# A change to a kernel

A Trainium2 kernel in Tile. Each change is traced through the code before it is run; then its result is given, and at the end why.

## The reference

~~~python
import numpy as np
import jax
import jax.numpy as jnp
def _softmax(x, axis=-1):
    return jax.nn.softmax(x, axis=axis)
def _gelu(x):
    return jax.nn.gelu(x, approximate=True)
def _silu(x):
    return jax.nn.silu(x)
def _sigmoid(x):
    return jax.nn.sigmoid(x)
def _layernorm(x, axis=-1, eps=1e-5):
    m = jnp.mean(x, axis=axis, keepdims=True)
    v = jnp.var(x, axis=axis, keepdims=True)
    return (x - m) / jnp.sqrt(v + eps)
def _scatter_add(tgt, idx, src, axis=0):
    return tgt.at[idx].add(src)
def _segment_sum(src, seg, n):
    return jax.ops.segment_sum(src, seg, n)
kernel_name = 'mk_rec_standalone_d1_rec_9f20fc'
def setup_inputs(seed: int = 0):
    np.random.seed(seed)
    _w = jnp.asarray
    def _rec_inputs():
        import jax
        import jax.numpy as jnp
        _rk = jax.random.key(seed)
        r_sparse_embedding = -9.29491e-06 + 0.100016 * jax.random.normal(jax.random.fold_in(_rk, 1), (1024, 39, 64), jnp.float32)
        return r_sparse_embedding
    r_sparse_embedding = _rec_inputs()
    def _L0_rec_setup():
        import jax, jax.numpy as jnp
        import numpy as np
        B, F, E = (2048, 39, 64)
        HID = [64, 64, 64]
        def _cin_layer(Xk, X0, W, b):
            O = W.shape[0]
            Hk, Fdim = (Xk.shape[1], X0.shape[1])
            Wr = W.reshape(O, Hk, Fdim)
            return jnp.einsum('bhe,bfe,ohf->boe', Xk, X0, Wr) + b[None, :, None]
        key = jax.random.key(seed)
        ks = jax.random.split(key, 10)
        x = jax.random.normal(ks[0], (B, F, E), dtype=jnp.float32) * 0.1
        in0, in12 = (F * F, F * HID[0])
        W0 = jax.random.normal(ks[1], (HID[0], in0), dtype=jnp.float32) * 0.02
        b0 = jnp.zeros((HID[0],), dtype=jnp.float32)
        W1 = jax.random.normal(ks[2], (HID[1], in12), dtype=jnp.float32) * 0.02
        b1 = jnp.zeros((HID[1],), dtype=jnp.float32)
        W2 = jax.random.normal(ks[3], (HID[2], in12), dtype=jnp.float32) * 0.02
        b2 = jnp.zeros((HID[2],), dtype=jnp.float32)
        fc_w = jax.random.normal(ks[4], (1, sum(HID)), dtype=jnp.float32) * 0.05
        fc_b = jnp.zeros((1,), dtype=jnp.float32)
        return {'sparse_embedding': x, 'W0': W0, 'b0': b0, 'W1': W1, 'b1': b1, 'W2': W2, 'b2': b2, 'fc_w': fc_w, 'fc_b': fc_b}
    _L0_rec_all = _L0_rec_setup()
    _L0_rec_in = {k: v for k, v in _L0_rec_all.items() if k in ('W0', 'b0', 'W1', 'b1', 'W2', 'b2', 'fc_w', 'fc_b', )}
    del _L0_rec_all
    return {
        "r_sparse_embedding": r_sparse_embedding,
        "L0_rec_W0": _L0_rec_in["W0"],
        "L0_rec_b0": _L0_rec_in["b0"],
        "L0_rec_W1": _L0_rec_in["W1"],
        "L0_rec_b1": _L0_rec_in["b1"],
        "L0_rec_W2": _L0_rec_in["W2"],
        "L0_rec_b2": _L0_rec_in["b2"],
        "L0_rec_fc_w": _L0_rec_in["fc_w"],
        "L0_rec_fc_b": _L0_rec_in["fc_b"],
    }
def reference(r_sparse_embedding, L0_rec_W0, L0_rec_b0, L0_rec_W1, L0_rec_b1, L0_rec_W2, L0_rec_b2, L0_rec_fc_w, L0_rec_fc_b):
    import jax
    import jax.numpy as jnp
    def _L0_rec_ref(sparse_embedding, W0, b0, W1, b1, W2, b2, fc_w, fc_b):
        import jax, jax.numpy as jnp
        import numpy as np
        B, F, E = (2048, 39, 64)
        HID = [64, 64, 64]
        def _cin_layer(Xk, X0, W, b):
            O = W.shape[0]
            Hk, Fdim = (Xk.shape[1], X0.shape[1])
            Wr = W.reshape(O, Hk, Fdim)
            return jnp.einsum('bhe,bfe,ohf->boe', Xk, X0, Wr) + b[None, :, None]
        X0 = sparse_embedding
        Xk = X0
        outs = []
        for W, b in ((W0, b0), (W1, b1), (W2, b2)):
            Xk = _cin_layer(Xk, X0, W, b)
            outs.append(Xk.sum(axis=-1))
        cin_output = jnp.concatenate(outs, axis=-1)
        return cin_output @ fc_w.T + fc_b
    y = _L0_rec_ref(r_sparse_embedding, L0_rec_W0, L0_rec_b0, L0_rec_W1, L0_rec_b1, L0_rec_W2, L0_rec_b2, L0_rec_fc_w, L0_rec_fc_b)
    return y
~~~

## The kernel

This version passes the check below. Parts that the changes do not touch are left out, as marked.

~~~python
from contextlib import ExitStack
import concourse.bass as bass
import concourse.tile as tile
from concourse import mybir
from concourse._compat import with_exitstack
F32 = mybir.dt.float32
I32 = mybir.dt.int32
AF = mybir.ActivationFunctionType
ALU = mybir.AluOpType
AX = mybir.AxisListType
B, F, E, H = 1024, 39, 64, 64
FH = F * H
FT = F + 1
NG = 3
K = NG * F
NX = 128 - K
NT = 5
STEP = (0, 2, 2, 3, 1)
BASE = (0, 35, 11, 1, 17)
OFFSET = (0, 1, 3, 2, -1)
ONLY = 9
PAIRS = ((0, 1), (0, 2), (3, 1), (3, 2), (0, 4), (3, 4))
NPAIR = len(PAIRS)
SQUARE = 32
NCHUNK = NPAIR + 2
MM = 512
SUB = 1024
BLK = 2048
NA = 10
NQ = NA // 2
NW = 3
NF = F // NW
BB = BLK // E
SB = SUB // E
NBLK = B // BB
NTAB = 3
NY = 3
TILES = 4
ROWS = 128 // TILES
NPART = NBLK // 2
WHOLE = (0, 1, NPART - 1)
SHIFT = (0, 1, 2, 3, 7, 11, 15, 19)
NK, NG5 = 4, 5
REST = F - ROWS
LEFT = len(SHIFT)
RIGHT = LEFT + 1
NSLOT = RIGHT + NG5
ODD = NK * NG5 + NK
LINEAR = ODD + 1
NTURN = (LINEAR + TILES) // TILES
YB = B // 4
U_STEPS = ((10, -29), (20, -8), (23, -2), (25, -36), (28, 32))
V_STEPS = ((0, -3), (20, 6), (25, 33), (28, -35), (31, -39))
def label(i, row):
    if row < K:
        return (row % F + BASE[i] + STEP[i] * (row // F)) % F
    e = row - K
    if i == NT - 1 and e < ONLY:
        return F
    return 3 * e + (e >= ONLY) + (e > ONLY) + OFFSET[i]
def small_labels(r):
    u = 4 + r + 2 * min(r, 23) + sum(by for at, by in U_STEPS if r >= at)
    return u, u + sum(by for at, by in V_STEPS if r >= at)
# ... lines 64 to 70 left out
    runs = []
# ... lines 72 to 90 left out
RUNS = [
    split([(label(i, row), label(k, row)) for row in range(128)], _taken) for i, k in PAIRS
]
RUNS.append(split([small_labels(r) for r in range(SQUARE)], _taken))
RUNS.append(split([(small_labels(r)[0], F) for r in range(SQUARE)], _taken))
# ... lines 96 to 98 left out
def cin_kernel(ctx: ExitStack, tc: tile.TileContext, x, w0t, b0, w1, b1, w2, b2, fc_w, fc_b, out):
    nc = tc.nc
    PSUM = bass.MemoryType.PSUM
    DRAM = bass.MemoryType.DRAM
    const = ctx.enter_context(tc.tile_pool(name="const", bufs=1))
    dram = ctx.enter_context(tc.tile_pool(name="dram", bufs=1, space=DRAM))
    prods = ctx.enter_context(tc.tile_pool(name="prods", bufs=4))
    psum = ctx.enter_context(tc.tile_pool(name="psum", bufs=8, space=PSUM))
    ctx.enter_context(tc.manual_schedule())
    xv = x.rearrange("b f e -> f b e")
    xd = [dram.tile([2 * FT, BLK], F32, name=f"xd{k}") for k in range(NTAB)]
    xh = [dram.tile([F, SUB], F32, name=f"xh{k}") for k in range(2)]
    def bank(name):
        return psum.tile([128, MM], F32, name=name, tag="po")
    def load(n, engine=nc.sync):
        first = n % 2 * FT
        engine.dma_start(
            xd[n // 2 % NTAB][first : first + F].rearrange("f (b e) -> f b e", e=E),
            xv[:, n * BB : (n + 1) * BB, :],
        )
    def gather_rows(dst, table, k):
        nc.gpsimd.indirect_dma_start(
            dst, None, table, bass.IndirectOffsetOnAxis(ap=lists[:, k : k + 1], axis=0)
        )
    def tiles_of(n):
        return rt[(n + (n // 2 == NPART - 1)) % 2]
    def roll(n, tiles=range(NT)):
        for i in tiles:
            k = n % 2 * NT + i
            gather_rows(tiles_of(n)[:, i], xd[n // 2 % NTAB][: FT if k < NT else 2 * FT], k)
    def roll_small(n):
        table = xd[n // 2 % NTAB].rearrange("f (t c) -> (f t) c", c=SUB)
        for k, dst in enumerate((ut, vt)):
            gather_rows(dst[n // 2 % 2], table, 2 * NT + k)
    wa = const.tile([128, NCHUNK, 3 * H], F32, name="wa")
    columns = const.tile([128, 3], F32, name="columns")
    v2 = const.tile([128, 128], F32, name="v2")
    v2v = v2.rearrange("p (low s b) -> p low s b", s=2, b=32)
    twice = const.tile([128, H, 2], F32, name="twice")
    b2s = const.tile([H, 1], F32, name="b2s")
    b1s = const.tile([128, 1], F32, name="b1s")
    b0s = const.tile([128, 1], F32, name="b0s")
    fc0s = columns[:, 1:2]
    fcb = const.tile([NY * 32, 1], F32, name="fcb")
    wfin = const.tile([H + F, 1], F32, name="wfin")
    kfin = const.tile([NY * 32, 1], F32, name="kfin")
    lists = const.tile([128, 2 * NT + 2], I32, name="lists")
    seat = const.tile([128, 1], F32, name="seat")
    place = const.tile([128, 1], I32, name="place")
    narrow = const.tile([128, NSLOT], I32, name="narrow")
    rt = [const.tile([128, NT, BLK], F32, name=f"r{k}") for k in range(2)]
    ut = [const.tile([128, SUB], F32, name=f"u{k}") for k in range(2)]
    vt = [const.tile([128, SUB], F32, name=f"v{k}") for k in range(2)]
    ones = const.tile([16, 2, 128], F32, name="ones")
    ones1 = const.tile([16, 2, 128], F32, name="ones1")
    both = const.tile([128, F * FT], F32, name="both")
    pairs = const.tile([128, NCHUNK, 128], F32, name="pairs")
    unit = const.tile([128, 128], F32, name="unit")
    def product(n, c, cols=slice(0, BLK), p=None):
        if p is None:
            p = prods.tile([128, BLK], F32, name="p", tag="p")
        if c < NPAIR:
            i, k = PAIRS[c]
            r = tiles_of(n)
            nc.vector.tensor_tensor(p[:, cols], r[:, i, cols], r[:, k, cols], ALU.mult)
        else:
            nc.vector.tensor_tensor(p[:, 0:SUB], ut[n // 2 % 2], vt[n // 2 % 2], ALU.mult)
        return p
    prep = tc.tile_pool(name="prep", bufs=1)
    with prep as prep:
        w2s = prep.tile([128, FH // 2], F32, name="w2s")
        w1s = prep.tile([128, FH // 2], F32, name="w1s")
        w0s = prep.tile([NW * F, NF * H], F32, name="w0s")
        flat = prep.tile([128, 4, NA, 32], F32, name="flat")
        fcrow = prep.tile([1, 3 * H], F32, name="fcrow")
        fcrow2 = prep.tile([1, 2, H, 2], F32, name="fcrow2")
        fc2 = prep.tile([128, H], F32, name="fc2")
        warm = prep.tile([1, 1], F32, name="warm")
        apart = prep.tile([128, 128], I32, name="apart")
        shifts = prep.tile([128, 3, NT], F32, name="shifts")
        steps_at = prep.tile([128, 2, 5], F32, name="steps_at")
        steps_by = prep.tile([128, 2, 5], F32, name="steps_by")
        lane = prep.tile([128, 1], I32, name="lane")
        parity = prep.tile([128, 2], I32, name="parity")
        mask = prep.tile([128, 2], F32, name="mask")
        nc.vector.memset(ones, 1.0)
        nc.vector.memset(fc2, 0.0)
        nc.vector.memset(v2, 0.0)
        nc.vector.memset(warm, 0.0)
        nc.vector.memset(wfin[0:H], 1.0)
        nc.sync.dma_start(fcrow, fc_w)
        def load_half(k):
            nc.scalar.dma_start(
                xh[k].rearrange("f (b e) -> b f e", e=E), x[k * SB : (k + 1) * SB]
            )
# ... lines 194 to 197 left out
        load_half(1)
        nc.gpsimd.iota(place, pattern=[[0, 1]], base=0, channel_multiplier=1)
        nc.gpsimd.iota(apart, pattern=[[1, 128]], base=0, channel_multiplier=-1)
        nc.scalar.copy(warm, warm)
        nc.scalar.copy(
            pairs.rearrange("p c n -> p (c n)"),
            nc.const_aps.tensor(0.0, (128, NCHUNK * 128), F32),
        )
        pv = [bank("pv") for _ in range(2)]
# ... lines 207 to 209 left out
        small = bank("small")
        def spin(n=1, cols=MM // 2):
            for _ in range(n):
                nc.tensor.matmul(
                    idle[:, 0:cols],
                    nc.const_aps.tensor(1.0, (128, 128), F32),
                    nc.const_aps.tensor(1.0, (128, cols), F32),
                    start=True,
                    stop=True,
                )
        spin(3)
        spin(1, MM // 4)
        tmp = prep.tile([128, 16], F32, name="tmp")
        wide = prep.tile([128, 5, NT], F32, name="wide")
        fields_of = prep.tile([128, NT], F32, name="fields_of")
        used = [0]
        def new():
            used[0] += 1
            return tmp[:, used[0] - 1 : used[0]]
        def step(x, at, by, out=None):
            out = new() if out is None else out
            nc.vector.tensor_scalar(out, x, at, by, ALU.is_ge, ALU.mult)
            return out
        def fused(out, x, scalar, y, op0, op1):
            nc.vector.scalar_tensor_tensor(out, x, scalar, y, op0, op1)
        row, j, f0, late, v, extra = (new() for _ in range(6))
        nc.vector.tensor_scalar(parity[:, 1:2], place, 1, None, ALU.bitwise_and)
        nc.gpsimd.tensor_copy(mask[:, 1:2], parity[:, 1:2])
        nc.gpsimd.tensor_scalar(mask[:, 0:1], mask[:, 1:2], -1.0, 1.0, ALU.mult, ALU.add)
        for i in range(NT):
            at = OFFSET[i] - 3 * K + (0 if i < NT - 1 else -F)
            for k, by in enumerate((STEP[i], BASE[i], at)):
                nc.gpsimd.memset(shifts[:, k, i : i + 1], float(by))
        one = ones[0:1, 0, 0:1]
        def double(dst, src):
            for s in range(2):
                nc.gpsimd.tensor_copy(dst[:, :, s], src)
        def turn(dst, row):
            nc.tensor.matmul(dst, row, one, start=True, stop=True)
        def turn_row(h, at, row, k):
            turn(small[h : h + H, at : at + 1], row[:, k * H : k * H + H])
        def turn_twice(at, row, k):
            turn(small[:, at : at + 1], row[:, k].rearrange("p h s -> p (h s)"))
        double(fcrow2[:, 1], fcrow[:, 2 * H : 3 * H])
        double(fcrow2[:, 0], fcrow[:, H : 2 * H])
        for k, series in enumerate((U_STEPS, V_STEPS)):
            for i, (at, by) in enumerate(series):
                nc.gpsimd.memset(steps_at[:, k, i : i + 1], float(at))
                nc.gpsimd.memset(steps_by[:, k, i : i + 1], float(by))
        bothv = both.rearrange("p (a b) -> p a b", b=FT)
        nc.gpsimd.memset(bothv[0:H, :, F], 0.0)
        first = pw[1][:, MM - 1 : MM]
        turn(first, fcrow2[:, 1].rearrange("p h s -> p (h s)"))
        spin(1, MM // 4)
        nc.vector.tensor_copy(row, place)
        step(row, F, 1.0, j)
        step(row, K + ONLY, 1.0, late)
        fused(j, row, 2.0 * F, j, ALU.is_ge, ALU.add)
        fused(v, row, float(K + ONLY + 1), late, ALU.is_ge, ALU.add)
        step(row, K, 1.0, extra)
        fused(f0, j, -float(F), row, ALU.mult, ALU.add)
        fused(v, row, 3.0, v, ALU.mult, ALU.add)
        nc.vector.tensor_scalar(wide[:, 0], shifts[:, 1], f0, None, ALU.add)
        nc.vector.tensor_scalar(wide[:, 3], shifts[:, 2], v, None, ALU.add)
        fused(wide[:, 1], shifts[:, 0], j, wide[:, 0], ALU.mult, ALU.add)
        nc.vector.tensor_scalar(
            wide[:, 3, NT - 1 : NT], wide[:, 3, NT - 1 : NT], late, float(F), ALU.mult, ALU.add
        )
        step(wide[:, 1], F, -float(F), wide[:, 2])
        nc.vector.tensor_tensor(wide[:, 1], wide[:, 1], wide[:, 2], ALU.add)
        nc.vector.tensor_tensor(wide[:, 4], wide[:, 3], wide[:, 1], ALU.subtract)
        fused(fields_of, wide[:, 4], extra, wide[:, 1], ALU.mult, ALU.add)
        nc.vector.tensor_copy(lists[:, 0:NT], fields_of)
        nc.vector.tensor_scalar(lists[:, NT : 2 * NT], fields_of, float(FT), None, ALU.add)
        nc.vector.tensor_scalar(fc2[:, 0::32], mask, first, None, ALU.mult)
        def fill_ones(k, engine, src):
            engine.dma_start(xd[k][F::FT].rearrange("r (p c) -> p r c", c=128), src)
        fill_ones(0, nc.gpsimd, ones)
        nc.vector.tensor_scalar(unit, apart, 0, None, ALU.is_equal)
        for h in (0, H):
            rows = slice(h, h + H)
# ... lines 291 to 294 left out
        both_of = prep.tile([128, 2], F32, name="both_of")
        jumps = prep.tile([128, 2], F32, name="jumps")
# ... lines 297 to 310 left out
        blocks = prep.tile([128, 2, 320], F32, name="blocks")
# ... lines 312 to 324 left out
        def turn_w0(k):
            n = min(128, NF * H - k * 128)
            nc.tensor.transpose(
                pw[k // 4][0:n, k % 4 * NW * F : (k % 4 + 1) * NW * F],
                w0s[:, k * 128 : k * 128 + n],
                unit[0 : NW * F, 0 : NW * F],
            )
# ... lines 332 to 343 left out
        def spread_v2(u, lo, n):
            rows = slice(H * u, H * u + H)
            nc.tensor.matmul(
                pv[u][:, 0:n],
                twice[rows].rearrange("p h s -> p (h s)"),
                column[rows, lo : lo + n],
                start=True,
                stop=True,
            )
# ... lines 353 to 356 left out
        for u, at, low, lo, n in ((0, 0, 1, 0, 20), (1, 0, 1, 20, 12), (1, 12, 0, 0, 7)):
# ... lines 358 to 405 left out
        for k, a in groups:
            new = NA * k - a
            rows = slice(NA * k, a + NA)
            copy = nc.scalar.copy if k < 3 else nc.vector.tensor_copy
            copy(bothv[H:128, rows, 0:32], flat[H:128, k, new:])
            if k > 1:
                first = slice(0, 3) if k == 2 else slice(k, k + 1)
                nc.scalar.copy(
                    bothv[H:128, NA * first.start : rows.stop, 32:FT].rearrange(
                        "h (k a) b -> h k a b", k=first.stop - first.start
# ... lines 416 to 418 left out
        first = [prods.tile([128, BLK], F32, name="p", tag="p") for _ in range(3)]
    def weight_rows(c):
        for at, n, a, b, sa, sb in RUNS[c]:
            out = pairs[:, c, at : at + n]
            def diagonal(p, q, sp, sq):
                at, by = p * FT + q, sp * FT + sq
                return both[:, at : at + by * (n - 1) + 1 : by]
            if b == F or a == b:
                nc.scalar.copy(out, diagonal(a, b, sa, sb))
            else:
                nc.vector.tensor_tensor(
                    out, diagonal(a, b, sa, sb), diagonal(b, a, sb, sa), ALU.add
                )
    def spread(c):
        for n in (SQUARE, 2 * SQUARE):
            nc.scalar.copy(pairs[:, c, n : 2 * n], pairs[:, c, 0:n])
    turned = []
    def weight_turn(c):
        place = len(turned) % 4 * 128
        if not place:
            tr = bank("tr")
        else:
            tr = turned[-1]
        turned.append(tr)
        nc.tensor.transpose(tr[:, place : place + 128], pairs[:, c], unit)
        nc.scalar.copy(wa[:, c, 0 : 2 * H], tr[:, place : place + 2 * H])
        nc.scalar.copy(wa[:, c, 2 * H :], tr[:, place : place + H])
    work = ctx.enter_context(tc.tile_pool(name="work", bufs=2))
    late = ctx.enter_context(tc.tile_pool(name="late", bufs=1))
    wc = late.tile([128, NTURN, 2 * H], F32, name="wc")
    wn = late.tile([128, TILES, NTURN, 2 * H], F32, name="wn")
    shift_of = late.tile([128, NSLOT], F32, name="shift_of")
    slot_of = late.tile([128, NSLOT], F32, name="slot_of")
    wrap_of = late.tile([128, NSLOT], F32, name="wrap_of")
    lane_of = late.tile([128, 1], I32, name="lane_of")
    scratch = late.tile([128, 4], F32, name="scratch")
    sums = const.tile([H + F, B], F32, name="sums")
    po, g = {}, {}
    def open_block(n):
        if n not in po:
            po[n] = [bank("po") for _ in range(BLK // MM)]
    def multiply(n, c, p, quarters=range(BLK // MM)):
        open_block(n)
        for m in quarters:
            side = m % 2 * H
            nc.tensor.matmul(
                po[n][m],
                wa[:, c, side : side + 2 * H],
                p[:, bass.ts(m, MM)],
                start=n % 2 == 0 and c == 0,
                stop=n % 2 == 1 and c == NPAIR - 1,
            )
    def join(n, p):
        open_block(n + 1)
        def tiles(t, side):
            rows = slice(SQUARE * t, SQUARE * t + SQUARE)
            return rows, po[n + t // 2][2 * t % 4 + side]
        for side in range(2):
            for t in range(4):
                for half in range(2):
                    rows, dst = tiles(t, side)
                    at = (side + half) * H
                    nc.tensor.matmul(
                        dst[half * H : half * H + H],
                        wa[rows, NPAIR, at : at + H],
                        p[rows, bass.ts(side, MM)],
                        start=t >= 2,
                        stop=t < 2 and half == side,
                    )
        for t in range(4):
            for side in range(2):
                rows, dst = tiles(t, side)
                half = (1 - side) * H
                nc.tensor.matmul(
                    dst[half : half + H],
                    wa[rows, NPAIR + 1, H : 2 * H],
                    ut[n // 2 % 2][rows, bass.ts(side, MM)],
                    start=False,
                    stop=t < 2,
                )
    flat_pairs = pairs.rearrange("p c n -> p (c n)")
    def slot_shifts():
        at = (*SHIFT, ROWS, *(ROWS + by for by in SHIFT[NK - 1 :]))
        for k, by in enumerate(at):
            nc.gpsimd.memset(shift_of[:, k : k + 1], float(by))
    def slot_lists():
        i, k, last, back = (scratch[:, m : m + 1] for m in range(4))
        def fused(out, x, scalar, y, op0, op1):
            nc.vector.scalar_tensor_tensor(out, x, scalar, y, op0, op1)
        nc.vector.tensor_scalar(lane_of, place, ROWS - 1, None, ALU.bitwise_and)
        nc.vector.tensor_copy(i, lane_of)
        nc.vector.tensor_scalar(k, i, float(REST), None, ALU.is_ge)
        for m in (2, 3):
            fused(k, i, float(m * REST), k, ALU.is_ge, ALU.add)
        nc.vector.tensor_scalar(last, i, float(4 * REST), None, ALU.is_ge)
        nc.vector.tensor_tensor(k, k, last, ALU.add)
        nc.vector.tensor_scalar(slot_of, shift_of, i, None, ALU.add)
        nc.vector.tensor_scalar(back, k, -float(REST), None, ALU.mult)
        fused(back, last, -float(F - REST + 3), back, ALU.mult, ALU.add)
        left, right = slot_of[:, LEFT:RIGHT], slot_of[:, RIGHT:]
        fused(left, k, 1.0 - REST, left, ALU.mult, ALU.add)
        nc.vector.tensor_scalar(right, right, back, None, ALU.add)
        nc.vector.tensor_scalar(wrap_of, slot_of, float(F), -float(F), ALU.is_ge, ALU.mult)
        nc.vector.tensor_tensor(slot_of, slot_of, wrap_of, ALU.add)
        fused(left, last, float(F), left, ALU.mult, ALU.max)
        nc.vector.tensor_scalar(narrow, slot_of, 2.0, seat, ALU.mult, ALU.add)
    def cells(a, b, *steps):
        one = both[:, a * FT + b : a * FT + b + 1]
        return bass.AP(one.tensor, one.offset, [list(one.ap[0]), *(list(s) for s in steps)])
    def part_rows():
        def add(out, a, b, *steps):
            return lambda: nc.vector.tensor_tensor(
                out,
                cells(a, b, *((da * FT + db, n) for da, db, n in steps)),
                cells(b, a, *((db * FT + da, n) for da, db, n in steps)),
                ALU.add,
            )
        def copy(out, a, b, *steps):
            return lambda: nc.scalar.copy(
                out, cells(a, b, *((da * FT + db, n) for da, db, n in steps))
            )
        found = []
        for j in range(NG5):
            out = flat_pairs[:, NK * j * ROWS : NK * (j + 1) * ROWS].rearrange(
                "p (k i) -> p k i", i=ROWS
            )
            b = SHIFT[NK - 1 + j]
            n = NK if j else NK - 1
            wrap = min(ROWS, F - b)
            found.append(add(out[:, 0:n, 0:wrap], 0, b, (1, 0, n), (1, 1, wrap)))
            if wrap < ROWS:
                found.append(add(out[:, 0:n, wrap:], wrap, 0, (1, 0, n), (1, 1, ROWS - wrap)))
            if not j:
                found.append(copy(out[:, n], b, b, (1, 1, ROWS)))
        out = flat_pairs[:, NK * NG5 * ROWS : LINEAR * ROWS].rearrange("p (j i) -> p j i", i=ROWS)
        for k in range(NK):
            at = REST * k
            runs = [(0, REST - k), (REST - k, REST)] if k else [(0, REST)]
            for lo, hi in runs:
                a = (ROWS + k + lo) % F
                found.append(
                    add(out[:, 1:, at + lo : at + hi], a, lo, (0, NK, NG5 - 1), (1, 1, hi - lo))
                )
        edge = F - ROWS - SHIFT[NK - 1]
        rest = out[:, 0, 0 : NK * REST].rearrange("p (k t) -> p k t", t=REST)
        n = NK - 1
        found.append(add(rest[:, 0:n, 0:edge], ROWS, F - edge, (1, 0, n), (1, 1, edge)))
        for k in range(n):
            ends = sorted({edge, max(edge, REST - k), REST})
            for lo, hi in zip(ends, ends[1:]):
                found.append(
                    add(rest[:, k, lo:hi], (ROWS + k + lo) % F, lo - edge, (1, 1, hi - lo))
                )
        found.append(copy(rest[:, n, 0:edge], F - edge, F - edge, (1, 1, edge)))
        found.append(copy(rest[:, n, edge:], 0, 0, (1, 1, REST - edge)))
        found.append(copy(out[:, :, NK * REST :], 0, F, (NK, 0, NG5), (1, 0, ROWS - NK * REST)))
        n = NG5 * (ROWS - NK * REST)
        at = LINEAR * ROWS + n - SHIFT[NK]
        found.append(copy(flat_pairs[:, at : at + F - n], n, F, (1, 0, F - n)))
        zeros = flat_pairs[:, LINEAR * ROWS : at]
        found.append(
            lambda: nc.scalar.copy(
                zeros, nc.const_aps.tensor(0.0, (128, zeros.shape[1]), F32)
            )
        )
        return found
# ... lines 585 to 602 left out
    def slot(k, j):
        alone = {6: ut[0], 7: vt[0], LEFT: ut[1], RIGHT + NK: vt[1]}
        if j in alone:
            return alone[j]
        at = j if j < 6 else 6 + j - RIGHT
        return rt[k % 2].rearrange("p i c -> p (i c)")[:, bass.ts(at, SUB)]
    def slots(k, first, n, side):
        at = 0 if first == 0 else 6
        wide = rt[k % 2].rearrange("p i c -> p (i c)")[:, at * SUB : (at + n) * SUB]
        return wide.rearrange("p (k c) -> p k c", c=SUB)[:, :, bass.ts(side, MM)]
    def gather_slots(k, *which):
        table = xd[k % NTAB].rearrange("f (t c) -> (f t) c", c=SUB)
        for j in which:
            nc.gpsimd.indirect_dma_start(
                slot(k, j),
                None,
                table,
                bass.IndirectOffsetOnAxis(ap=narrow[:, j : j + 1], axis=0),
            )
    def part_product(k, group, side):
        p = prods.tile([128, BLK], F32, name="p", tag="p")
        if group == "odd":
            nc.vector.tensor_tensor(p[:, 0:SUB], slot(k, LEFT), slot(k, RIGHT + NK), ALU.mult)
            return p, [(ODD, 0), (ODD, 1)]
        one = NK - 1 + group if group < NG5 else LEFT
        many = 0 if group < NG5 else RIGHT
        nc.vector.tensor_tensor(
            p.rearrange("p (k c) -> p k c", k=NK),
            slots(k, many, NK, side),
            slot(k, one)[:, bass.ts(side, MM)].unsqueeze(1).to_broadcast([128, NK, MM]),
            ALU.mult,
        )
        return p, [(NK * group + j, side) for j in range(NK)]
    opened = set()
    def open_part(k, side):
        if 2 * k + side not in po:
            po[2 * k + side] = [bank("po") for _ in range(TILES)]
    def weights(c, s):
        q, u = c // TILES, c % TILES
        rows = slice(ROWS * s, ROWS * s + ROWS)
        return wc[rows, q] if s == u else wn[rows, u, q]
    def part_multiply(k, units, p, last):
        for u, (c, side) in enumerate(units):
            open_part(k, side)
# ... lines 647 to 659 left out
    def part_linear(k):
        for s in range(TILES):
            rows = slice(ROWS * s, ROWS * s + ROWS)
            for side in range(2):
                half = (1 - (s + side) % 2) * H
                nc.tensor.matmul(
                    po[2 * k + side][s][half : half + H],
                    weights(LINEAR, s)[:, H : 2 * H],
                    slot(k, NK)[rows, bass.ts(side, MM)],
                    start=False,
                    stop=False,
                )
    def part_fields(k):
        for side in range(2):
            for b in range(2):
                if side:
                    gt = work.tile([H + F, SUB], F32, name="g", tag="g")
                else:
                    gt = spare[b]
                g[k, side, b] = gt
                rows = xd[k % NTAB][b * FT : b * FT + F]
                nc.sync.dma_start(
                    gt[H : H + F].rearrange("p (h c) -> p h c", h=2),
                    rows.rearrange("f (h s c) -> f h s c", s=2, c=MM)[:, :, side],
                )
    def part_finish(k, side):
        z = [work.tile([128, MM], F32, name="z", tag="z") for _ in range(2)]
        then = [
            finish_bank(2 * k + side, s, (s + side) % 2, z[s // 2], g[k, side, s // 2], s % 2)
            for s in range(TILES)
        ]
        for do in then:
            do()
    def part_sum(k, side, b):
        at = 2 * k * BB + b * BB
        nc.vector.tensor_reduce(
            sums[:, at : at + BB].rearrange("p (h s b) -> p h s b", h=2, s=2)[:, :, side],
            g[k, side, b].rearrange("p (h b e) -> p h b e", h=2, e=E),
            AX.X,
            ALU.add,
        )
    def fields(n):
        g[n] = []
        for m in range(BLK // SUB):
            gt = work.tile([H + F, SUB], F32, name="g", tag="g")
            nc.scalar.copy(gt[H : H + F], tiles_of(n)[0:F, 0, bass.ts(m, SUB)])
            g[n].append(gt)
    def finish_bank(n, m, odd, z, gt, place):
        one, other = slice(odd * H, odd * H + H), slice(H - odd * H, 2 * H - odd * H)
        nc.scalar.activation(z[one], po[n][m][other], AF.Identity, bias=fc0s[other])
        at = bass.ts(place, MM)
        return lambda: nc.vector.scalar_tensor_tensor(
            gt[0:H, at], po[n][m][one], b0s[one], z[one], ALU.add, ALU.mult
        )
    def finish(n, sum_too=True):
        z = [work.tile([128, MM], F32, name="z", tag="z") for _ in range(BLK // SUB)]
        then = [
            finish_bank(n, m, m % 2, z[m // 2], g[n][m // 2], m % 2) for m in range(BLK // MM)
        ]
        for m in range(BLK // MM):
            then[m]()
            if m % 2 and sum_too:
                sum_up(n, m // 2)
    def sum_up(n, m):
        b_at = n * BB + m * SB
        nc.vector.tensor_reduce(
            sums[:, b_at : b_at + SB],
            g[n][m].rearrange("p (b e) -> p b e", e=E),
            AX.X,
            ALU.add,
        )
    def finish_quarter(n, m):
        z = work.tile([128, MM], F32, name="z", tag="z")
        finish_bank(n, m, m % 2, z, g[n][m // 2], m % 2)()
        b_at = n * BB + m * MM // E
        nc.vector.tensor_reduce(
            sums[:, b_at : b_at + MM // E],
            g[n][m // 2][:, bass.ts(m % 2, MM)].rearrange("p (b e) -> p b e", e=E),
            AX.X,
            ALU.add,
        )
    def last_weights(pk):
        for low, at, n in ((1, 0, 32), (0, 32, F - 32)):
            nc.tensor.matmul(
                pk[at : at + n, 0:1], v2v[:, low, 0, 0:n], b1s, start=True, stop=True
            )
        fc1 = v2v[:, 0, 0, F - 32 : FT - 32]
        total = pk[0 : NY * 32, 1:2]
        nc.tensor.matmul(total, b1s.to_broadcast([128, NY * 32]), fc1, start=True, stop=False)
        nc.tensor.matmul(
            total, b2s.to_broadcast([H, NY * 32]), columns[0:H, 2:3], start=False, stop=True
        )
        nc.scalar.copy(wfin[H : H + F], pk[0:F, 0:1])
        nc.scalar.activation(kfin, total, AF.Identity, bias=fcb, scale=float(E))
    AHEAD = 4
    TAIL = 2
    def whole_steps(k):
        n = 2 * k
        return [(n, c) for c in range(NPAIR + 1)] + [(n + 1, c) for c in range(NPAIR)]
    PART = (
        *((0, 0), (1, 0), (0, 1), (1, 1), (2, 0), (2, 1), (3, 0), (3, 1), ("odd", 0)),
# ... lines 761 to 763 left out
    for k in range(NPART):
        steps += whole_steps(k) if k in WHOLE else [(k, *t) for t in PART]
    over = {at: s[0] for at, s in enumerate(steps) if len(s) == 2 and s[1] == NPAIR - s[0] % 2}
    where = {s: at for at, s in enumerate(steps)}
    spare = [flat_pairs[0 : H + F], both[0 : H + F, 0:SUB]]
    AREA = (*range(6), *range(RIGHT, RIGHT + NK))
    first_part = WHOLE[-2] + 1
    last_part = WHOLE[-1] - 1
    p = {}
    for k, (n, c) in enumerate(steps[:3]):
        p[n, c] = first[k]
        if k != 1:
            weight_rows(c)
        if not k:
            weight_turn(c)
            spin()
        if k < 2:
            for m in range(2):
                product(n, c, slice(m * MM, (m + 1) * MM), p[n, c])
                if not k and not m:
                    weight_rows(steps[1][1])
        else:
            product(n, c, halves[0], p[n, c])
    nc.scalar.copy(columns[0:H, 1:3], small[0:H, 1:3])
    nc.scalar.copy(fc0s[H:128], small[H:128, 1:2])
    for at, (n, c) in enumerate(steps[:3]):
        if at < 2:
            weight_rows(steps[at + 3][1])
        product(n, c, halves[1], p[n, c])
    n, c = steps[3]
    p[n, c] = product(n, c, halves[0])
    product(n, c, halves[1], p[n, c])
    for k, (n, c) in enumerate(steps[:3]):
        multiply(n, c, p[n, c], (0,))
        if k < 2:
            weight_turn(steps[k + 1][1])
        multiply(n, c, p[n, c], (1,))
    units_of = {}
    sums_due = []
    rows_due = []
    def whole_step(at, n, c):
        if (n, c) in ((0, NPAIR - 1), (2, 0)):
            load(2 * n + 4 - n // 2 * 2)
            load(2 * n + 5 - n // 2 * 2)
        quarters = range(BLK // MM)
        if at < 3:
            quarters = quarters[2:]
        if at < NPAIR and at > 1:
            multiply(n, c, p[n, c], quarters[:1])
            weight_turn(steps[at + 1][1])
            quarters = quarters[1:]
            if at == NPAIR - 1:
                multiply(n, c, p[n, c], quarters[:2])
                weight_turn(NPAIR + 1)
                quarters = quarters[2:]
        if (n, c) == (2, NPAIR - 1):
            multiply(n, c, p[n, c], quarters[:2])
            quarters = quarters[2:]
            part_turns(first_part)
        if c == NPAIR:
            join(n, p.pop((n, c)))
            if n == 2:
                gather_slots(first_part, LEFT, RIGHT + NK, 7, *range(RIGHT, RIGHT + NK))
        else:
            multiply(n, c, p.pop((n, c)), quarters)
        if not at:
            fields(0)
            slot_shifts()
            nc.scalar.copy(ones1, ones)
            fill_ones(1, nc.sync, ones1)
            for k in (2, 3):
                load(k)
        if at == NPAIR - 2:
            weight_rows(NPAIR + 1)
            for k in (NPAIR, NPAIR + 1):
                spread(k)
        if (n, c) == (1, NPAIR - 1):
            rows_due.extend(part_rows())
    def part_step(k, group, side):
        step = k, group, side
        tail = group == NG5
        part_multiply(k, units_of.pop(step), p.pop(step), tail)
        if (group, side) == (0, 1):
            part_linear(k)
        if tail:
            part_finish(k, side)
            sums_due.extend((k, side, b) for b in range(2))
    def make(at):
        step = steps[at]
        if len(step) == 2:
            n, c = step
            if NK < at <= NPAIR:
                weight_rows(c)
            p[n, c] = product(n, c)
            if c == NPAIR - 1 and n < 2:
                roll(n + 2)
                if not n:
                    roll_small(2)
            if (n, c) == (2, NPAIR - 1):
                gather_slots(first_part, *range(7))
            return
        p[step], units_of[step] = part_product(*step)
        k, at = step[0], PART.index(step[1:])
        if at < len(AREA) and k < last_part:
            gather_slots(k + 1, AREA[at])
        elif at < NT and k == last_part:
            roll(2 * NPART - 2, (at,))
        if k < last_part:
            gather_slots(k + 1, *{7: (6,), 8: (RIGHT + NK,), 11: (7,), 12: (LEFT,)}.get(at, ()))
        elif at == len(PART) - 1:
            roll(2 * NPART - 1)
            roll_small(2 * NPART - 2)
    for at, step in enumerate(steps[:-TAIL]):
        if len(step) == 2:
            whole_step(at, *step)
        else:
            part_step(*step)
        joint = at in over and len(steps[at + 1]) == 3
        if joint:
            finish(over[at], False)
            sums_due.extend((over[at], m) for m in range(2))
        if at - 1 in over and len(step) == 2:
            finish(over[at - 1])
            fields(over[at - 1] + 1)
        if at + AHEAD < len(steps):
            make(at + AHEAD)
        if sums_due and not joint and not (len(step) == 3 and step[1] in (4, NG5)):
            due = sums_due.pop(0)
            if len(due) == 2:
                sum_up(*due)
            else:
                part_sum(*due)
            if not sums_due and len(step) == 2:
                fields(step[0])
        if step == (2, 0):
            slot_lists()
        for do in rows_due[:6]:
            do()
        del rows_due[:6]
        if len(step) == 3 and step[1:] == (2, 1):
            part_fields(step[0])
        k = step[0] if len(step) == 3 else step[0] // 2
        if step == (3, 1) or len(step) == 3 and step[1:] == (2, 1) and k + 3 < NPART:
            load(2 * k + 6)
            load(2 * k + 7)
    for m in range(BLK // MM):
        for n, c in steps[-TAIL:]:
            multiply(n, c, p[n, c], (m,))
        finish_quarter(NBLK - 1, m)
    last_weights(bank("pk"))
    y = const.tile([NY * 32, YB], F32, name="y")
    yl = const.tile([1, YB], F32, name="yl")
    outv = out.rearrange("(t b) o -> t (b o)", b=YB)
    done = YB - MM // E
    py = bank("py")
    for t in range(NY):
        nc.tensor.matmul(
            py[32 * t : 32 * t + 32, 0:YB],
            wfin.to_broadcast([H + F, 32]),
# ... lines 923 to 926 left out
    nc.scalar.activation(y, py[0 : NY * 32, 0:YB], AF.Identity, bias=kfin)
    nc.sync.dma_start(outv[0:NY], y[0 : NY * 32 : 32])
    for lo, hi in ((0, done), (done, YB)):
        py = bank("py")[0:1, 0 : hi - lo]
        nc.tensor.matmul(
            py, wfin, sums[:, NY * YB + lo : NY * YB + hi], start=True, stop=True
        )
        if hi < YB:
            nc.scalar.activation(yl[:, lo:hi], py, AF.Identity, bias=kfin[0:1])
        else:
            nc.vector.tensor_scalar(yl[:, lo:hi], py, kfin[0:1], None, ALU.add)
    nc.scalar.dma_start(outv[NY : NY + 1], yl)
def kernel(
# ... lines 940 to 948 left out
):
    import numpy as np
    import concourse.bacc as bacc
    from concourse.bass_utils import run_bass_kernel_spmd
# ... lines 953 to 964 left out
    arrays, args = {}, []
    for name, a in ins.items():
        a = np.ascontiguousarray(a)
        arrays[f"in_{name}"] = a
        args.append(
            nc.dram_tensor(f"in_{name}", a.shape, mybir.dt.from_np(a.dtype), kind="ExternalInput").ap()
        )
    args.append(nc.dram_tensor("out_y", (B, 1), F32, kind="ExternalOutput").ap())
# ... lines 973 to 977 left out
~~~

## The check

Each version is built for the chip and then run in the instruction-level simulator with its race detector on. The run must end, and the outputs must be finite and agree with the reference within bounds. A version can fail by a data race, a semaphore race, a deadlock, NaN or inf, wrong values, a read of memory that it has not written, or a refusal by the build. The simulator fills memory that was never written with NaN and refuses most reads of bytes that still belong to an earlier tile. Tile gives a tile its slot at its first write; tiles of one tag take their slots in the order in which the code first writes them, while other ready work may be reordered; a deadlock over slots is found when the kernel is built. The race detector takes semaphore waits and drains, with what follows from them, as order. Queue order serves between TensorE's matmuls and transposes, except in the row-tile case below; on another engine it does not order a compute instruction's write after an earlier compute instruction's read, whatever the distance. It also counts as data races, when nothing orders them, two engines on one PSUM bank and 32-partition quadrant, reads included; two matmuls from different row tiles of one tiling mode into one bank and quadrant; and two Pool instructions in which different Q7 cores both read or both write the same 16 partitions, the cores being counted from each operand's start partition. A wait on an engine's compute instruction covers its earlier compute instructions. Most reads of SBUF or PSUM bytes last written under another tensor's name are refused, padding included.

## Change 1, to the kernel above

~~~diff
--- before.py
+++ after.py
@@ -1,4 +1,5 @@
 from contextlib import ExitStack
+from itertools import zip_longest
 import concourse.bass as bass
 import concourse.tile as tile
 from concourse import mybir
@@ -146,6 +147,7 @@
     seat = const.tile([128, 1], F32, name="seat")
     place = const.tile([128, 1], I32, name="place")
     narrow = const.tile([128, NSLOT], I32, name="narrow")
+    shift_of = const.tile([128, NSLOT], F32, name="shift_of")
     rt = [const.tile([128, NT, BLK], F32, name=f"r{k}") for k in range(2)]
     ut = [const.tile([128, SUB], F32, name=f"u{k}") for k in range(2)]
     vt = [const.tile([128, SUB], F32, name=f"v{k}") for k in range(2)]
@@ -240,6 +242,8 @@
             at = OFFSET[i] - 3 * K + (0 if i < NT - 1 else -F)
             for k, by in enumerate((STEP[i], BASE[i], at)):
                 nc.gpsimd.memset(shifts[:, k, i : i + 1], float(by))
+        for k, by in enumerate((*SHIFT, ROWS, *(ROWS + by for by in SHIFT[NK - 1 :]))):
+            nc.gpsimd.memset(shift_of[:, k : k + 1], float(by))
         one = ones[0:1, 0, 0:1]
         def double(dst, src):
             for s in range(2):
@@ -447,7 +451,6 @@
     late = ctx.enter_context(tc.tile_pool(name="late", bufs=1))
     wc = late.tile([128, NTURN, 2 * H], F32, name="wc")
     wn = late.tile([128, TILES, NTURN, 2 * H], F32, name="wn")
-    shift_of = late.tile([128, NSLOT], F32, name="shift_of")
     slot_of = late.tile([128, NSLOT], F32, name="slot_of")
     wrap_of = late.tile([128, NSLOT], F32, name="wrap_of")
     lane_of = late.tile([128, 1], I32, name="lane_of")
@@ -497,31 +500,31 @@
                     stop=t < 2,
                 )
     flat_pairs = pairs.rearrange("p c n -> p (c n)")
-    def slot_shifts():
-        at = (*SHIFT, ROWS, *(ROWS + by for by in SHIFT[NK - 1 :]))
-        for k, by in enumerate(at):
-            nc.gpsimd.memset(shift_of[:, k : k + 1], float(by))
     def slot_lists():
         i, k, last, back = (scratch[:, m : m + 1] for m in range(4))
-        def fused(out, x, scalar, y, op0, op1):
-            nc.vector.scalar_tensor_tensor(out, x, scalar, y, op0, op1)
-        nc.vector.tensor_scalar(lane_of, place, ROWS - 1, None, ALU.bitwise_and)
-        nc.vector.tensor_copy(i, lane_of)
-        nc.vector.tensor_scalar(k, i, float(REST), None, ALU.is_ge)
+        found = []
+        def due(do, *args):
+            found.append(lambda: do(*args))
+        scalar, tensor = nc.vector.tensor_scalar, nc.vector.tensor_tensor
+        fused = nc.vector.scalar_tensor_tensor
+        due(scalar, lane_of, place, ROWS - 1, None, ALU.bitwise_and)
+        due(nc.vector.tensor_copy, i, lane_of)
+        due(scalar, k, i, float(REST), None, ALU.is_ge)
         for m in (2, 3):
-            fused(k, i, float(m * REST), k, ALU.is_ge, ALU.add)
-        nc.vector.tensor_scalar(last, i, float(4 * REST), None, ALU.is_ge)
-        nc.vector.tensor_tensor(k, k, last, ALU.add)
-        nc.vector.tensor_scalar(slot_of, shift_of, i, None, ALU.add)
-        nc.vector.tensor_scalar(back, k, -float(REST), None, ALU.mult)
-        fused(back, last, -float(F - REST + 3), back, ALU.mult, ALU.add)
+            due(fused, k, i, float(m * REST), k, ALU.is_ge, ALU.add)
+        due(scalar, last, i, float(4 * REST), None, ALU.is_ge)
+        due(tensor, k, k, last, ALU.add)
+        due(scalar, slot_of, shift_of, i, None, ALU.add)
+        due(scalar, back, k, -float(REST), None, ALU.mult)
+        due(fused, back, last, -float(F - REST + 3), back, ALU.mult, ALU.add)
         left, right = slot_of[:, LEFT:RIGHT], slot_of[:, RIGHT:]
-        fused(left, k, 1.0 - REST, left, ALU.mult, ALU.add)
-        nc.vector.tensor_scalar(right, right, back, None, ALU.add)
-        nc.vector.tensor_scalar(wrap_of, slot_of, float(F), -float(F), ALU.is_ge, ALU.mult)
-        nc.vector.tensor_tensor(slot_of, slot_of, wrap_of, ALU.add)
-        fused(left, last, float(F), left, ALU.mult, ALU.max)
-        nc.vector.tensor_scalar(narrow, slot_of, 2.0, seat, ALU.mult, ALU.add)
+        due(fused, left, k, 1.0 - REST, left, ALU.mult, ALU.add)
+        due(scalar, right, right, back, None, ALU.add)
+        due(scalar, wrap_of, slot_of, float(F), -float(F), ALU.is_ge, ALU.mult)
+        due(tensor, slot_of, slot_of, wrap_of, ALU.add)
+        due(fused, left, last, float(F), left, ALU.mult, ALU.max)
+        due(scalar, narrow, slot_of, 2.0, seat, ALU.mult, ALU.add)
+        return found
     def cells(a, b, *steps):
         one = both[:, a * FT + b : a * FT + b + 1]
         return bass.AP(one.tensor, one.offset, [list(one.ap[0]), *(list(s) for s in steps)])
@@ -716,10 +719,12 @@
         then = [
             finish_bank(n, m, m % 2, z[m // 2], g[n][m // 2], m % 2) for m in range(BLK // MM)
         ]
-        for m in range(BLK // MM):
-            then[m]()
-            if m % 2 and sum_too:
-                sum_up(n, m // 2)
+        def piece(k):
+            for m in (2 * k, 2 * k + 1):
+                then[m]()
+            if sum_too:
+                sum_up(n, k)
+        return piece
     def sum_up(n, m):
         b_at = n * BB + m * SB
         nc.vector.tensor_reduce(
@@ -801,7 +806,14 @@
     units_of = {}
     sums_due = []
     rows_due = []
+    ends = []
+    rolls_due = []
     def whole_step(at, n, c):
+        if at == NPAIR - 1:
+            nc.scalar.copy(ones1, ones)
+            fill_ones(1, nc.sync, ones1)
+            for k in (2, 3):
+                load(k)
         if (n, c) in ((0, NPAIR - 1), (2, 0)):
             load(2 * n + 4 - n // 2 * 2)
             load(2 * n + 5 - n // 2 * 2)
@@ -828,17 +840,13 @@
             multiply(n, c, p.pop((n, c)), quarters)
         if not at:
             fields(0)
-            slot_shifts()
-            nc.scalar.copy(ones1, ones)
-            fill_ones(1, nc.sync, ones1)
-            for k in (2, 3):
-                load(k)
         if at == NPAIR - 2:
             weight_rows(NPAIR + 1)
             for k in (NPAIR, NPAIR + 1):
                 spread(k)
-        if (n, c) == (1, NPAIR - 1):
-            rows_due.extend(part_rows())
+        if at == NK:
+            for pair in zip_longest(slot_lists(), part_rows()):
+                rows_due.extend(do for do in pair if do)
     def part_step(k, group, side):
         step = k, group, side
         tail = group == NG5
@@ -856,11 +864,11 @@
                 weight_rows(c)
             p[n, c] = product(n, c)
             if c == NPAIR - 1 and n < 2:
-                roll(n + 2)
+                rolls_due.append(lambda: roll(n + 2))
                 if not n:
-                    roll_small(2)
+                    rolls_due.append(lambda: roll_small(2))
             if (n, c) == (2, NPAIR - 1):
-                gather_slots(first_part, *range(7))
+                rolls_due.append(lambda: gather_slots(first_part, *range(7)))
             return
         p[step], units_of[step] = part_product(*step)
         k, at = step[0], PART.index(step[1:])
@@ -880,13 +888,27 @@
             part_step(*step)
         joint = at in over and len(steps[at + 1]) == 3
         if joint:
-            finish(over[at], False)
+            for m, piece in enumerate([finish(over[at], False)] * 2):
+                piece(m)
             sums_due.extend((over[at], m) for m in range(2))
         if at - 1 in over and len(step) == 2:
-            finish(over[at - 1])
-            fields(over[at - 1] + 1)
+            n = over[at - 1]
+            piece = finish(n)
+            ends.extend((lambda: piece(0), lambda: (piece(1), fields(n + 1))))
+            if n > 1:
+                for do in ends:
+                    do()
+                ends.clear()
+        for do in rows_due[:12]:
+            do()
+        del rows_due[:12]
         if at + AHEAD < len(steps):
             make(at + AHEAD)
+        for do in ends[:1]:
+            do()
+        del ends[:1]
+        while not ends and rolls_due:
+            rolls_due.pop(0)()
         if sums_due and not joint and not (len(step) == 3 and step[1] in (4, NG5)):
             due = sums_due.pop(0)
             if len(due) == 2:
@@ -895,11 +917,6 @@
                 part_sum(*due)
             if not sums_due and len(step) == 2:
                 fields(step[0])
-        if step == (2, 0):
-            slot_lists()
-        for do in rows_due[:6]:
-            do()
-        del rows_due[:6]
         if len(step) == 3 and step[1:] == (2, 1):
             part_fields(step[0])
         k = step[0] if len(step) == 3 else step[0] // 2
~~~

### Trace

1. The diff in order.
- Import of `zip_longest`.
- `shift_of` [128, NSLOT] F32 goes from `late` to `const`; its Pool memsets move into the prep section.
- `slot_lists` returns closures on `lane_of`, `scratch`, `slot_of`, `wrap_of`, `narrow`; `slot_shifts` goes away.
- `finish` returns `piece(k)`, touching `z`, `g`, `sums` and the `po` banks.
- `whole_step`: the `ones1` copy, `fill_ones(1)`, `load(2)` and `load(3)` (all of `xd[1]`) move from `at == 0` to `at == NPAIR - 1`. `rows_due` is filled at `at == NK`, not at step (1, 5).
- `make`: `roll`, `roll_small` and `gather_slots(first_part, ...)` are queued in `rolls_due`.
- Main loop: `ends` holds deferred pieces, `rows_due` drains 12 per trip before `make`, and `rolls_due` drains while `ends` is empty.

2. `shift_of`. NSLOT = RIGHT + NG5 = 9 + 5 = 14, and the enumerated tuple has 8 + 1 + 5 = 14 entries. All 14 columns are written by `nc.gpsimd.memset` under the same name before `slot_lists` reads them. The operand is in SBUF, which Pool can write. The tile is 56 bytes per partition of data, moved between pools, so no space sum is needed. Closed by the memset loop in the prep section.

3. `slot_lists`. Arguments are bound through `due(do, *args)`, so `m` in the loop over (2, 3) is evaluated when queued. The slices `left` and `right` exist before use. There are 16 closures, in the same order as before. `zip_longest` yields pairs and `if do` drops the None fillers, so each list keeps its order.

4. Step indices. NBLK = 1024 / 32 = 32, NPART = 16, WHOLE = (0, 1, 15). Steps 0..6 are (0, 0)..(0, 6), steps 7..12 are (1, 0)..(1, 5), steps 13..19 are (2, 0)..(2, 6), steps 20..25 are (3, 0)..(3, 5). So `over` holds 6→0, 12→1, 19→2, 25→3 at the start.

5. Does `part_rows` at trip 4 overwrite `pairs` before a transpose reads it? Twelve closures alternate, six of them from `part_rows`: group 0 gives an add and a copy, group 1 one add (wrap 32), group 2 two adds (wrap 28), group 3 its first. They write chunks 0..3 of `pairs`. `weight_turn` of chunk 0 comes in the preamble with 1 and 2, chunk 3 at trip 2, chunk 4 at trip 3, chunk 5 at trip 4 inside `whole_step`. Chunks 6 and 7 are turned inside `whole_step(5)`, before trip 5 drains more. `weight_rows(5)`, `weight_rows(6)` and `weight_rows(7)` are issued at trips 1, 2 and 4, before the drain. Every overwrite follows its readers in the code, and Tile tracks WAR on these tiles, so this closes.

6. Late binding in `ends`. The lambdas read the outer `n` and `piece`. At trip 7, n = 0: `piece(0)` runs in trip 7, `piece(1)` and `fields(1)` in trip 8. Neither name is rebound until trip 13, where the same happens with n = 1 through trip 14. At trip 20, n = 2, all run at once. The loop at trip 25 rebinds `piece` with `ends` empty. At the last, (31, 0) finishes n = 30 at once. The `z` activations are still issued by `finish` itself, and `sum_up(n, k)` follows both halves as before. Closed.

7. `rolls_due` closures. `n` there is local to each call of `make`, so `roll(n + 2)` keeps its own value. Closed.

8. When does `roll(2)` run, relative to the load of its table? Trip 0 calls `make(4)`, step (0, 4), which queues nothing. Trip 1 calls `make(5)`, step (0, 5): `c == NPAIR - 1 and n < 2` holds, so `roll(2)` and `roll_small(2)` are queued. Then `for do in ends[:1]` does nothing, and `while not ends and rolls_due: rolls_due.pop(0)()` runs both in trip 1, since `ends` is first filled at trip 7. The queue therefore delays nothing here.

9. What does `roll(2)` read? n = 2 gives k = 0..4 and the table `xd[n // 2 % NTAB][:FT]`, which is `xd[1][:40]`. `roll_small(2)` reads `xd[1]` as rows of SUB elements.

10. Who writes `xd[1]`? `load(2)` writes rows 0..38, `load(3)` rows 40..78, `fill_ones(1)` rows 39 and 79. These now stand under `if at == NPAIR - 1`, that is trip 5. In the old code they stood under `if not at`, trip 0, ahead of the gathers of trip 1. Printed writes before that are `fill_ones(0)` on `xd[0]`; `load(4)` and `load(5)` go to `xd[2]`, also at trip 5. Some prep lines are left out and are not guessed at; the printed lines supply nothing in `xd[1]` before trip 1.

11. Can scheduling put the load first? Tile derives dependencies from the accesses in traced order. A gather traced at trip 1 before the writes of trip 5 gets no RAW edge on them; the later loads instead get a WAR edge on the gather. So the gather is kept ahead of the loads. It reads DRAM bytes no instruction has written, and the tile has no slot yet, since a slot comes at first write. This is certain on every schedule.

12. Consequences otherwise: `rt[0]`, `ut[1]` and `vt[1]` would hold those bytes, and products (2, c) would carry them into the `po` banks, so NaN would follow if the read itself were let through. `roll(3)` is queued at trip 8, when `make(12)` builds (1, 5), and runs in that trip once `ends` empties, after trip 5; it is sound. `gather_slots` for part 2 is queued at trip 14, after `narrow` is written.

13. Weighing: the list, piece and row reorderings close on their lines. The moved loads against the undelayed `roll(2)` do not. The forecast is that the gathers of trip 1 read the never-written `xd[1]`; NaN in the products is the second form the same fault could take.

Verdict before the run: it reads memory that it has not written, or goes out of bounds (chance of passing: 4 in 100).

### Result

The version produced NaN or inf.

~~~text
NonfiniteError: xd1_69 has 262144 nan elements, 100% of the runs that the gather moves
~~~

## Trying a fix

Steps 8 to 11 found this fault. `xd1_69` is `xd[1]`, and 262144 is 128 rows times BLK = 2048, one gather of `roll(2)`. The repair must trace the queued gathers after the loads of trip 5; holding the queue keeps the change's later loads.

~~~diff
--- before.py
+++ after.py
@@ -908,5 +908,5 @@
             do()
         del ends[:1]
-        while not ends and rolls_due:
+        while not ends and rolls_due and at >= NPAIR - 1:
             rolls_due.pop(0)()
         if sums_due and not joint and not (len(step) == 3 and step[1] in (4, NG5)):
~~~

`roll(2)` and `roll_small(2)` now run late in trip 5, after `load(2)`, `load(3)` and `fill_ones(1)`, so all 80 rows of `xd[1]` are written. Their first reader, product (2, 0), is built in trip 9, still later. Trips 8 and 14 drain as before, and no tile is added. What remains is a second fault that the stopped run hid, perhaps in the deferred pieces or the earlier part rows, whose accesses all recount in order. Chance of passing: 89 in 100.

The patched version passed the check.

The run confirms that holding the queue until trip 5 cures the read: `load(2)`, `load(3)` and `fill_ones(1)` are now traced ahead of `roll(2)` and `roll_small(2)`, so the gathers move written rows. The patched version was not run on a chip. It keeps the change's later loads and gives up the early gathers of trip 1. Moving the writers back under `if not at` is another place to mend, not run here.

## Why change 1 failed

The rule that decides the case: memory never written holds NaN in the simulator, and Tile draws a read-after-write edge only from a write traced earlier. Both come from the check's terms and the traced accesses. Before the change the writers of `xd[1]` stood under `if not at`, in trip 0, ahead of the gathers. A chip would be harmed too: the gather would read whatever the DRAM held, and the later loads come too late (not run).

The trace in hindsight. The cause was reached exactly; the form was ranked wrongly. Steps 8 to 11 decided it: the queue drains in trip 1 and the writers come in trip 5.

Step 13 is right that the gathers of trip 1 read the never-written `xd[1]`, but it ranked NaN second and looked for it in the products: the message reports NaN already at the gather, before any product. Step 11 is false in "the tile has no slot yet": `xd[1]` is a DRAM tile, from the pool `dram`.

The patched version's pass settles in simulation the doubts closed in steps 5 to 7. Step 10 set the unprinted prep lines aside; the 100% count confirms that they supply nothing in the rows which that gather moves.

To carry over. When a change moves a table's loads to a later trip and puts its gathers in a queue, run the queue's guard by hand from the first trip and check that it really delays the gathers past the loads.
